# A change to a kernel

A Trainium2 kernel in raw Bass. Each change is traced through the code before it is run; then its result is given, and at the end why.

## The inputs

From the reference program:

~~~python
kernel_name = 'mk_early_fusion_d1_tok_img768_r4_377022'
~~~

The reference program's inputs, by name, type and shape:

~~~text
x: float32 [32, 3, 64, 64]
txt: float32 [32, 32, 192]
L0_tok_gamma: float32 [3840]
L0_tok_beta: float32 [3840]
L0_tok_W: float32 [3840, 192]
L0_tok_b: float32 [192]
L0_attn_w_qkv: float32 [192, 576]
L0_attn_w_proj: float32 [192, 192]
L0_attn_b_proj: float32 [192]
L0_attn_temperature: float32 [12, 1, 1]
L0_ffn_b2: float32 [192]
L0_ffn_W1: int32 [768, 192]
L0_ffn_b1: int32 [768]
L0_ffn_W2: int32 [192, 768]
L0_ffn_gelu_lut: int32 [64]
~~~

## The kernel

This version passes the check below. Parts that the changes do not touch are left out, as marked.

~~~python
import struct
from contextlib import ExitStack
import concourse.bass as bass
from concourse import mybir
ALU = mybir.AluOpType
ACT = mybir.ActivationFunctionType
AX = mybir.AxisListType
F32 = mybir.dt.float32
BF16 = mybir.dt.bfloat16
I32 = mybir.dt.int32
I8 = mybir.dt.int8
ds = bass.ds
P = 128
NB = 32
NTOK = 48
NPATCH = 4
E = 192
EC = 96
C2 = E // EC
T = NTOK // 4
TT = NPATCH
NROW = NB * NTOK
PIX = 16
WIN = PIX + 2
CH = 3
ROWS = CH * WIN
NXM = 6
NA = WIN // NXM
KC = WIN * NXM
NCH = NA * CH
NWIN = WIN * ROWS
CP = 3
NPL = KC + NXM
ROW_SHIFTS = (0, -1, 1)
PATCH_DIM = PIX * PIX * 15
SHIFTS = ((0, 0), (0, -1), (0, 1), (-1, 0), (1, 0))
NS = len(SHIFTS)
ORDER = (0, 1, 2, 3, 4)
ALL, FIRST, REST = range(6), range(3), range(3, 6)
SP_WEIGHTS = ((0, ALL), (2, ALL), (3, REST), (4, ALL))
ACT_WEIGHTS = ((1, ALL), (3, FIRST))
HEADS = 12
D = 16
PAIRS = HEADS // 2
KPAD = 64
SCALE = D ** -0.5
NI = NB // 2
EPS = 1e-5
F = 768
FC = F // P
SIGN = (1, 3, 5)
LUT = 64
GT = 4
NG = T // GT
NORM_ACT = 2
NGT = GT * P
MAGIC = 1.5 * 2.0 ** 23
S_IN = 0.02
M1 = 0.02 * 0.01 / 0.05
S_OUT = 0.01 * 0.01
LUT_SHIFT = 118
ZP_G = 120.0
PIECE_AT = ((0, 4, 2, 5, 1, 3), (0, 3, 1, 4, 2, 5))
PIECE, FIRST_PIECE = 352, (0, 160)
MASK_COPIES = (((0, 4), (2, 5), (1, 3)), ((0, 1), (2, 4), (3, 5)))
def slot_of(head, buf):
    return PIECE_AT[buf][head // 2] * 2 + head % 2
WT_BANKS = (6, 7)
TEXT_AFTER = (0, 0, 0, 8)
TEXT_EARLY = 2
TOGETHER = ((0, 1), (2,), (3,))
BIAS_BETWEEN = ((4,), (5, 6), (7, 8, 9, 10, 11))
Y_BANKS = (0, 1, 3, 7, 0, 1)
B_QT = 2
HID_BANKS = (4, 5, 6, 3, 7)
XT_BANKS = (0, 1, 4)
BIAS_AFTER = {5: (0, 1, 2), 11: (3, 4)}
OUT_BANKS = (0, 1)
B_QA, B_QB, B_S, B_PT, B_O, B_SUM = 0, 1, 2, 6, 7, 2
B_LAST = {NI - 3: 3, NI - 2: 4, NI - 1: 5}
AT_C, AT_V, AT_O = 4 * NTOK, 6 * NTOK, 2 * P
def turned_at(i):
    return B_QA if i == NI - 1 else B_PT
def later(i, n):
    return i >= n
def exists(i):
    return 0 <= i < NI
def placement(s, xm):
    oy, ox = SHIFTS[s]
    a0 = 0 if xm - 1 - ox >= 0 else 1
    x0 = NXM * a0 + xm - 1 - ox
    return x0, a0, (PIX - 1 - x0) // NXM + 1, NXM * (1 + oy) + xm
def bits(value):
    return struct.unpack("<I", struct.pack("<f", value))[0] >> 16
def two_counts(first, second):
    return struct.unpack("<f", struct.pack("<I", bits(second) << 16 | bits(first)))[0]
def build(nc, x, txt, gamma, beta, w_tok, b_tok, w_qkv, w_proj, b_proj, temp, b2, w1, b1, w2, lut, out):
    with ExitStack() as ctx:
        def sb(name, shape, dt=F32):
            return ctx.enter_context(nc.sbuf_tensor(name, shape, dt))
        def sem(name):
            return ctx.enter_context(nc.semaphore(name))
        ps = ctx.enter_context(nc.psum_tensor("ps", [P, 8, 512], F32))
        psb = ps[:, :, :].bitcast(BF16)
        ident = sb("ident", [P, P])
        identb = sb("identb", [P, P], BF16)
        ones = sb("ones", [P, P])
        onesb = sb("onesb", [P, 2, P], BF16)
        zcol = sb("zcol", [P, ROWS])
        place = sb("place", [WIN, NPL])
        row_shift = sb("row_shift", [PIX, WIN + 2])
        own_head = sb("own_head", [P, 2])
        eye = sb("eye", [P, NTOK])
        dheads = sb("dheads", [P, HEADS, NTOK])
        dmask = sb("dmask", [P, 2, HEADS, NTOK])
# ... lines 116 to 122 left out
        eps_in = sb("eps_in", [P, 1])
        mhalf = sb("mhalf", [P, T])
        mean_t = sb("mean_t", [P, TT])
        var_t = sb("var_t", [P, TT])
        rstd_t = sb("rstd_t", [P, TT])
        xt = sb("xt", [KC, TT, NCH, P])
# ... lines 129 to 139 left out
        hn_mem = sb("hn_mem", [P, T * E])
        hn = hn_mem[:, :].rearrange("p (t e) -> p t e", t=T)
        sq = wa_mem[:, 0:TT * NWIN].rearrange("p (b k) -> p b k", b=TT)
        stats = sb("stats", [P, T, 6])
        mv = sb("mv", [P, T, 2])
        var1 = sb("var1", [P, T])
        less_mean = sb("less_mean", [P, T])
        text_off = sb("text_off", [P, T])
        rstd = sb("rstd", [P, T])
        hnt_mem = sb("hnt_mem", [P, C2 * NB * KPAD])
        hnt = hnt_mem[0:EC, :].rearrange("p (c n) -> p c n", c=C2)
# ... lines 151 to 233 left out
        sq_ready = sem("sq_ready")
        sq_summed = sem("sq_summed")
        var_ready = sem("var_ready")
        rstd_ready = sem("rstd_ready")
        xt_ps = sem("xt_ps")
# ... lines 239 to 248 left out
        h_ready = sem("h_ready")
        lnv_ready = sem("lnv_ready")
        lns_ready = sem("lns_ready")
        text_scaled = sem("text_scaled")
        text_mean = sem("text_mean")
        text_ready = sem("text_ready")
        hn_ready = sem("hn_ready")
        hnt_ps = sem("hnt_ps")
# ... lines 257 to 308 left out
        def in_image(t):
            lo, hi = max(0, PIX * t - 1), min(64, PIX * t + PIX + 1)
            return lo - (PIX * t - 1), hi - lo, xs_rows[:, :, lo:hi]
        def window(t):
            at = PIX * t - 1
            parts = {0: ((1, NXM - 1), (NXM, WIN - NXM)), TT - 1: ((0, WIN - NXM), (WIN - NXM, NXM - 1))}.get(t, ((0, WIN),))
            return [(d0, n, xs_rows[:, :, at + d0:at + d0 + n]) for d0, n in parts]
        def of_window(tile, d0, n):
            k = tile.rearrange("p (a k m) -> p k a m", a=NA, m=NXM)
            if n < NXM:
                return k[:, :, d0 // NXM, d0 % NXM:d0 % NXM + n]
            return k[:, :, d0 // NXM:(d0 + n) // NXM]
        def columns(src, n):
            return src if n < NXM else src.rearrange("p k (a m) -> p k a m", m=NXM)
        count_bank = psb[:, 2, 0:NWIN]
        count_rows = count_bank.rearrange("p (k x) -> p k x", x=WIN)
        def acc(ch):
            return ps[0:KC, 5 + (ch - CP) // 2, (ch - CP) % 2 * E:(ch - CP) % 2 * E + E]
        def gb_bank(v):
            return ps[0:WIN, 4 + v, 0:2 * PIX * 15].rearrange("p (k x j) -> p k x j", k=2, x=PIX)
# ... lines 329 to 334 left out
        def squares(t):
            return sq[:, t]
        def load_rows(eng, q):
            lo, hi = max(0, PIX * q - 1), min(64, PIX * q + PIX + 1)
            r0 = lo - (PIX * q - 1)
            eng.wait_ge(halo_zero, 2)
            eng.dma_start(xs_mem[q:P:NPATCH, :].rearrange("p (c r) -> p c r", c=CH)[:, :, r0 * 64:(r0 + hi - lo) * 64],
                          x[:, :, lo:hi, :].rearrange("b c r x -> b c (r x)")).then_inc(x_in, 16)
        def place_weights(eng, s, parts):
            eng.wait_ge(wa_zero[s], 1)
            for xm in parts:
                x0, a0, na, at = placement(s, xm)
                eng.dma_start(wa[at:at + NXM * (PIX - 1) + 1:NXM, s, CH * a0:CH * (a0 + na), :].rearrange("p (a c) e -> p a (c e)", c=CH),
                              w_rows[:, x0:PIX:NXM, s * CH:s * CH + CH, :].rearrange("y x c e -> y x (c e)")).then_inc(w_in[s], 16)
        def hnt_copy(act, t, n):
            act.wait_ge(hnt_ps, n + 1)
            nc.scalar.copy(hnt_tok[:, :, t], ps[0:EC, n % 3, 0:2 * P].rearrange("p (c b q) -> p c b q", c=2, q=4)).then_inc(hnt_ready, 1)
        def layernorm_stats(tiles, then):
            for t in tiles:
                ins = nc.vector.bn_stats(stats[:, t, :], h[:, t])
            then(ins)
            for t in tiles:
                ins = nc.vector.bn_aggr(mv[:, t, :], stats[:, t, :])
            then(ins)
        def normalize(t):
            nc.vector.tensor_scalar(hn[:, t], h[:, t], mv[:, t, 0:1], rstd[:, t:t + 1],
                                    ALU.subtract, ALU.mult).then_inc(hn_ready, 1)
        def turn(pe, t, n):
            if t >= TT:
                pe.wait_ge(text_ready, t - TT + 1)
            else:
                pe.wait_ge(hn_ready, t + 1)
            if n >= 3:
                pe.wait_ge(hnt_ready, n - 2)
            for c in range(C2):
                last = nc.tensor.transpose(ps[0:EC, n % 3, c * P:(c + 1) * P], hn[:, t, c * EC:(c + 1) * EC], ident[:, :])
            last.then_inc(hnt_ps, 1)
        block = ctx.enter_context(nc.Block())
# ... lines 373 to 401 left out
        def _(pool):
            nstep = [0]
            def then(ins):
                nstep[0] += 1
                ins.then_inc(pool_step, 1)
                pool.wait_ge(pool_step, nstep[0])
            gp = nc.gpsimd
            gp.memset(ones[:, :], 1.0).then_inc(ones_ready, 1)
            gp.memset(mhalf[:, :], -0.5)
            then(gp.memset(row_shift[:, :], 0.0))
            gp.affine_select(out=row_shift[:, :], in_=row_shift[:, :], compare_op=ALU.not_equal, fill=1.0,
                             base=2, pattern=[[-1, WIN + 2]], channel_multiplier=1).then_inc(ident_ready, 1)
            gp.memset(wa[:, ORDER[1]], 0.0).then_inc(wa_zero[ORDER[1]], 1)
            gp.memset(gbw[:, :, :, :, :], 0.0).then_inc(gbw_zero, 1)
            then(gp.memset(place[:, :], 0.0))
            gp.affine_select(out=place[:, :], in_=place[:, :], compare_op=ALU.not_equal, fill=1.0,
                             base=NXM, pattern=[[-1, NPL]], channel_multiplier=NXM).then_inc(ident_ready, 1)
            gp.memset(wa[:, ORDER[3]], 0.0).then_inc(wa_zero[ORDER[3]], 1)
            then(gp.memset(ident[:, :], 0.0))
            then(gp.affine_select(out=ident[:, :], in_=ident[:, :], compare_op=ALU.not_equal, fill=1.0,
                                  base=0, pattern=[[-1, P]], channel_multiplier=1))
            gp.memset(onesb[:, 1], 2.0)
            gp.memset(onesb[:, 0], 1.0).then_inc(consts_ready, 1)
            gp.memset(wa[:, ORDER[4]], 0.0).then_inc(wa_zero[ORDER[4]], 1)
            then(gp.memset(eye[:, :], 0.0))
            then(gp.affine_select(out=eye[:, :], in_=eye[:, :], compare_op=ALU.not_equal, fill=1.0,
                                  base=0, pattern=[[-1, NTOK]], channel_multiplier=1))
            then(gp.affine_select(out=eye[:, :], in_=eye[:, :], compare_op=ALU.not_equal, fill=1.0,
                                  base=-KPAD, pattern=[[-1, NTOK]], channel_multiplier=1))
            gp.memset(q_ab[:, :, 4 * NTOK:], 0.0)
            gp.memset(q_c[:, :, 2 * NTOK:], 0.0).then_inc(pads_zero, 1)
            gp.iota(kidx[:, :], pattern=[[1, LUT]], base=0, channel_multiplier=0).then_inc(pads_zero, 1)
            gp.memset(vb[:, :, :, :, :, :, :], 0.0).then_inc(pads_zero, 1)
            gp.memset(hnt[:, :, :].rearrange("p c (b n) -> p c b n", n=KPAD)[:, :, :, NTOK:KPAD], 0.0).then_inc(pads_zero, 1)
            pool.wait_ge(gbp_ready, 1)
            for n, s in enumerate(ORDER):
                pool.wait_ge(w_in[s], 16 * 6)
                scale = gbp[:, 0, s, 0:CP].unsqueeze(2).broadcast_to([KC, CP, E])
                if n == 0:
                    gp.tensor_tensor(we[:, 0:CP], wa[:, s, 0:CP], scale, ALU.mult).then_inc(folded, 1)
                else:
                    if n >= 2:
                        pool.wait_ge(folded, n)
                    gp.tensor_tensor(scaled[:, :, :], wa[:, s, 0:CP], scale, ALU.mult).then_inc(scaled_ready, 1)
                    pool.wait_ge(scaled_ready, n)
                    pool.wait_ge(folded, n)
                    gp.tensor_tensor(we[:, 0:CP], we[:, 0:CP], scaled[:, :, :], ALU.add).then_inc(folded, 1)
            pool.wait_ge(temp_in, 16)
            then(gp.tensor_tensor(dheads[:, :], eye[:, :].unsqueeze(1).broadcast_to([P, HEADS, NTOK]),
                                  tempb[:, :].unsqueeze(2).broadcast_to([P, HEADS, NTOK]), ALU.mult))
            then(gp.tensor_scalar(dheads[:, :], dheads[:, :], -1.0, 1.0, ALU.mult, ALU.add))
            by_pair = dheads[:, :, :].rearrange("p (j e) k -> p j (e k)", e=2)
            for buf in range(2):
                pieces = dmask[:, buf].rearrange("p (j e) k -> p j (e k)", e=2)
                for first, second in MASK_COPIES[buf]:
                    to, then_to = PIECE_AT[buf][first], PIECE_AT[buf][second]
                    gp.tensor_copy(pieces[:, to:then_to + 1:then_to - to], by_pair[:, first:second + 1:second - first]).then_inc(dmask_ready, 1)
            for t in range(TT):
                pool.wait_ge(centred[t], 3)
            gp.memset(pr[:, :, :, NTOK:KPAD], 0.0).then_inc(pads_zero, 1)
            def add_bias(t):
                if t >= TT:
                    pool.wait_ge(text_ready, t - TT + 1)
                else:
                    pool.wait_ge(hn_ready, t + 1)
                gp.tensor_tensor(h[:, t], h[:, t], bp[:, :], ALU.add).then_inc(h_bias, 1)
            pool.wait_ge(bp_in, 16)
            pool.wait_ge(var_ready, 1)
            gp.tensor_tensor(rstd_t[:, :], var_t[:, :], mhalf[:, 0:TT], ALU.pow).then_inc(rstd_ready, 1)
            pool.wait_ge(lnv_ready, 1)
            gp.tensor_tensor(rstd[:, TT:T], var1[:, TT:T], mhalf[:, 0:T - TT], ALU.pow).then_inc(text_scaled, 1)
            pool.wait_ge(text_scaled, 1)
            pool.wait_ge(text_mean, 1)
            gp.tensor_tensor(text_off[:, TT:T], less_mean[:, TT:T], rstd[:, TT:T], ALU.mult).then_inc(text_scaled, 1)
            for n, tiles in enumerate(TOGETHER):
                lo, hi = tiles[0], tiles[-1] + 1
                pool.wait_ge(lnv_ready, n + 2)
                gp.tensor_tensor(rstd[:, lo:hi], var1[:, lo:hi], mhalf[:, 0:hi - lo], ALU.pow).then_inc(lns_ready, 1)
                for t in BIAS_BETWEEN[n]:
                    add_bias(t)
            def shift(i, buf):
                pool.wait_ge(max_ready, i + 1)
                gp.tensor_tensor(sm[:, buf], sm[:, buf],
                                 mx[:, buf].unsqueeze(2).broadcast_to([P, HEADS, NTOK]),
                                 ALU.subtract).then_inc(shifted, 1)
            def divide(i, buf):
                pool.wait_ge(rs_ready, i + 1)
                gp.tensor_tensor(pr[:, i % 4, :, 0:NTOK], pr[:, i % 4, :, 0:NTOK],
                                 rs[:, buf].unsqueeze(2).broadcast_to([P, HEADS, NTOK]),
                                 ALU.mult).then_inc(divided, 1)
            for t in range(TT):
                add_bias(t)
            for i in range(0, NI, 2):
                shift(i, 0)
                if exists(i + 2):
                    shift(i + 1, 1)
                divide(i, 0)
                if exists(i + 2):
                    divide(i + 1, 1)
            pool.wait_ge(cb_ready, 1)
            def add_constant(gi):
                pool.wait_ge(qb_ready, min(gi + 2, NG))
                for t in range(GT * gi, GT * gi + GT):
                    gp.tensor_tensor(h[:, t], h[:, t], cb[:, :], ALU.add).then_inc(h2_bias, 1)
                pool.wait_ge(h2_bias, GT * (gi + 1))
            def add_residual(gi):
                for k in range(2):
                    pool.wait_ge(yo_scaled, 2 * gi + k + 1)
                    r = slice(GT * gi + 2 * k, GT * gi + 2 * k + 2)
                    gp.tensor_tensor(yo[:, r], yo[:, r], h[:, r], ALU.add).then_inc(y_ready, 1)
            add_constant(0)
            add_constant(1)
            add_constant(2)
            add_residual(0)
            add_residual(1)
        @block.scalar
        def _(act):
            a = nc.scalar
            act.dma_start(gb[:, 0], gamma.rearrange("(y k) -> y k", y=PIX)).then_inc(gb_in, 16)
            act.dma_start(gb[:, 1], beta.rearrange("(y k) -> y k", y=PIX)).then_inc(gb_in, 16)
            load_rows(act, 2)
            load_rows(act, 3)
            for s, parts in ACT_WEIGHTS:
                place_weights(act, s, parts)
            act.wait_ge(zcol_ready, 2)
            a.activation(warm[:, :], zcol[:, 0:1], ACT.Exp).then_inc(exp_table, 1)
            def square(t):
                act.wait_ge(centred[t], 3)
                a.square(squares(t).rearrange("p (k a m) -> p k a m", a=NA, m=NXM), of_window(xc[:, t], 0, WIN)).then_inc(sq_ready, 1)
            def centre(t):
                act.wait_ge(mean_ready, t + 1)
                parts = window(t)
                for d0, n, src in parts:
                    a.activation(of_window(xc[:, t], d0, n), columns(src, n), ACT.Identity,
                                 bias=mean_t[:, t:t + 1]).then_inc(centred[t], 3 if len(parts) == 1 else 1)
                if len(parts) == 2:
                    col = 0 if t == 0 else WIN - 1
                    a.activation(of_window(xc[:, t], col, 1), zcol[:, :].unsqueeze(2), ACT.Identity,
                                 bias=mean_t[:, t:t + 1]).then_inc(centred[t], 1)
            def xt_copy(t):
                for c0 in range(0, NCH, 3):
                    j = 3 * t + c0 // 3
                    act.wait_ge(xt_ps, j + 1)
                    a.copy(xt[:, t, c0:c0 + 3, :], ps[0:KC, XT_BANKS[j % 3], 0:3 * P].rearrange("p (c k) -> p c k", c=3)).then_inc(xt_act, 1)
            centre(0)
            centre(1)
            xt_copy(0)
            centre(2)
            xt_copy(1)
            centre(3)
            xt_copy(2)
            xt_copy(3)
            act.wait_ge(folded, 3)
            act.wait_ge(we_ready, 1)
            for t in range(TT):
                square(t)
                if t == 1:
                    act.wait_ge(bpart_ps, 1)
                    a.mul(bpart[:, :], ps[:, 3, 0:E], 1.0 / 32).then_inc(bpart_ready, 1)
            act.wait_ge(brow_ps, 1)
            a.copy(brow[:, :], ps[:, 3, 0:E]).then_inc(brow_ready, 1)
            act.wait_ge(w1_in, 16)
            a.copy(w1b[:, :, :], w1i[:, :, :]).then_inc(w_cast, 1)
            act.wait_ge(w2_in, 16)
            a.copy(w2b[:, :, :], w2i[:, :, :]).then_inc(w_cast, 1)
            act.wait_ge(text_scaled, 2)
            for t in range(TT, T):
                a.activation(hn[:, t], h[:, t], ACT.Identity, bias=text_off[:, t:t + 1], scale=rstd[:, t:t + 1]).then_inc(text_ready, 1)
            for n in range(T):
                hnt_copy(act, n + TT if n < T - TT else n - (T - TT), n)
            def w_copy(u):
                act.wait_ge(wt_ps, u + 1)
                bank = WT_BANKS[u % 2]
                if u < 2:
                    a.copy(w1t[:, :, 3 * u:3 * u + 3, :].rearrange("p c n k -> p n c k"),
                           psb[0:EC, bank, 0:6 * P].rearrange("p (n c k) -> p n c k", n=3, c=C2)).then_inc(wt_ready, 1)
                else:
                    a.mul(w2t[:, u % 2:FC:2, :], psb[:, bank, 0:3 * E].rearrange("p (n e) -> p n e", n=3),
                          0.5 if u % 2 in SIGN else 1.0).then_inc(wt_ready, 1)
            def q_copy(i):
                gp = i // 2 % 2
                act.wait_ge(proj_ps, i + 2)
                if later(i, 4):
                    act.wait_ge(scores_ps, i - 2)
                a.mul(q_ab[:, gp, 0:4 * NTOK], ps[:, B_QA, 0:4 * NTOK], SCALE).then_inc(q_ready, 1)
                a.mul(q_c[:, gp, 0:2 * NTOK], ps[:, B_QA, AT_C:AT_C + 2 * NTOK], SCALE).then_inc(q_ready, 1)
            def v_copy(i):
                act.wait_ge(pv_ps, i + 2)
                if later(i, 4):
                    act.wait_ge(o_ps, i - 2)
                for m in range(2):
                    for eo in range(2):
                        a.copy(vb[KPAD * eo:KPAD * eo + KPAD, i // 2 % 2, :, m, :, eo, 0:D],
                               ps[KPAD * m:KPAD * m + KPAD, B_QA:B_QB + 1, AT_V:AT_V + E].rearrange(
                                   "p b (j e d) -> p e b j d", e=2, d=D)[:, eo]).then_inc(v_ready, 1)
            def exp(i, buf):
                if i == NI - 1:
                    act.wait_ge(shifted_last, 1)
                else:
                    act.wait_ge(shifted, i + 1)
                if later(i, 4):
                    act.wait_ge(pt_ps, 2 * (i - 3))
                a.activation(pr[:, i % 4, :, 0:NTOK], sm[:, buf], ACT.Exp).then_inc(probs_ready, 1)
            def pt_copy(i, buf, parts=(0, 1)):
                if later(i, 2):
                    act.wait_ge(o_ps, i - 1)
                for n in parts:
                    bank, pairs = ((B_PT + 1, slice(4, PAIRS)), (B_PT, slice(0, 4)))[n]
                    act.wait_ge(pt_ps, 2 * i + n + 1)
                    count = pairs.stop - pairs.start
                    a.copy(pt[:, buf, pairs], ps[:, bank, 0:count * P].rearrange("p (j m k) -> p j m k", j=count, m=2)[:, :, :, 0:NTOK]).then_inc(pt_ready, 1)
            def aot_copy(i):
                act.wait_ge(o_ps, i + 1)
                bank, at = (B_LAST[i], 0) if i in B_LAST else (B_O, AT_O)
                o = ps[0:EC, bank, at:at + C2 * 2 * NTOK].rearrange("p (c m k) -> p c m k", c=2, m=2)
                for c in range(C2):
                    a.copy(aot_img[:, c, :, 2 * i:2 * i + 2, :].rearrange("p t m q -> p m t q"),
                           o[:, c].rearrange("p m (t q) -> p m t q", q=4)).then_inc(aot_ready, 1)
# ... lines 620 to 652 left out
            a.copy(wsum[:, :], ps[:, B_SUM, 0:E]).then_inc(wsum_ps, 1)
            a.sqrt(warm[:, :], var1[:, 0:1]).then_inc(sqrt_table, 1)
            n_steps = act.value_load(steps_i[0:1, 0:1], min_val=0, max_val=LUT)
            def ln2_std(gi):
                act.wait_ge(ln2v, gi + 1)
                a.activation(rstd[:, GT * gi:GT * gi + GT], mv[:, GT * gi:GT * gi + GT, 1], ACT.Sqrt,
                             bias=eps_in[:, 0:1], scale=S_IN * S_IN).then_inc(ln2s, 1)
            def ln2_norm(gi):
                act.wait_ge(rq_ready, 2 * (gi + 1))
                if gi >= 2:
                    act.wait_ge(qb_ready, gi - 1)
                for k in range(NORM_ACT):
                    t = GT * gi + k
                    a.activation(q8[:, gi % 2, k], h[:, t], ACT.Identity, bias=bq[:, t:t + 1],
                                 scale=rq[:, t:t + 1]).then_inc(qn_ready, 1)
            def widen(gi):
                act.wait_ge(qn_dve, (GT - NORM_ACT) * (gi + 1))
                act.wait_ge(qn_ready, NORM_ACT * (gi + 1))
                if gi >= 2:
                    act.wait_ge(qt_ps, gi - 1)
                a.copy(qb[:, gi % 2], q8[:, gi % 2]).then_inc(qb_ready, 1)
            def qt_copy(gi):
                act.wait_ge(qt_ps, gi + 1)
                if gi >= 2:
                    act.wait_ge(f1_ps, FC * (gi - 1))
                a.copy(qt[:, gi % 2], psb[0:EC, B_QT, :].rearrange("p (c k) -> p c k", c=2)).then_inc(qt_ready, 1)
            def signs(gi, chunks=SIGN):
                for n in chunks:
                    job = FC * gi + n
                    act.wait_ge(f1_ps, job + 1)
                    if gi >= 2:
                        act.wait_ge(f2_ps, 2 * (gi - 1))
                    with act.If(n_steps < 2):
                        a.activation(g[:, gi % 2, n, :], ps[:, HID_BANKS[job % len(HID_BANKS)], :], ACT.Sign,
                                     bias=afast[:, n:n + 1]).then_inc(g_act, 1)
            def scale_out(gi, halves=(0, 1)):
                for k in halves:
                    act.wait_ge(f2_ps, 2 * gi + k + 1)
                    r = slice(GT * gi + 2 * k, GT * gi + 2 * k + 2)
                    a.activation(yo[:, r], ps[:, OUT_BANKS[k], 0:2 * E].rearrange("p (t e) -> p t e", t=2), ACT.Copy,
                                 scale=sfin[:, 0:1]).then_inc(yo_scaled, 1)
            ln2_std(0)
            ln2_norm(0)
# ... lines 696 to 719 left out
        def _(dve):
            v = nc.vector
            nstep = [0]
            def then(ins):
                nstep[0] += 1
                ins.then_inc(dve_step, 1)
                dve.wait_ge(dve_step, nstep[0])
            v.memset(xs[:, :, 0, :], 0.0).then_inc(halo_zero, 1)
            v.memset(xs[:, :, WIN - 1, :], 0.0).then_inc(halo_zero, 1)
            v.memset(zcol[:, :], 0.0).then_inc(zcol_ready, 1)
            v.memset(eps_in[:, :], S_IN * S_IN * EPS).then_inc(zcol_ready, 1)
            v.memset(wa[:, ORDER[0]], 0.0).then_inc(wa_zero[ORDER[0]], 1)
            v.memset(wa[:, ORDER[2]], 0.0).then_inc(wa_zero[ORDER[2]], 1)
# ... lines 733 to 737 left out
                last = count[:, :, rows, WIN // 2 - 1:WIN // 2]
                if low:
                    v.memset(last, two_counts(high, low)).then_inc(count_ready, 1)
                else:
                    v.memset(last.bitcast(I32), bits(high)).then_inc(count_ready, 1)
            dve.wait_ge(gbw_zero, 1)
            for s, (oy, ox) in enumerate(SHIFTS):
                dve.wait_ge(gb_ps, ROW_SHIFTS.index(oy) + 1)
                v.tensor_copy(gbw[:, :, s, 1 + ox:1 + ox + PIX, :],
                              gb_bank(ROW_SHIFTS.index(oy))[:, :, :, s * CH:s * CH + CH]).then_inc(gbw_ready, 1)
            dve.wait_ge(consts_ready, 1)
            v.tensor_copy(identb[:, :], ident[:, :]).then_inc(dve_consts, 1)
            v.tensor_reduce(own_head[:, :], ident[:, :].rearrange("p (g e x) -> p e g x", e=2, x=D),
                            AX.XY, ALU.add).then_inc(dve_consts, 1)
            dve.wait_ge(gbp_ps, 1)
            v.tensor_copy(gbp[:, :, :, :], ps[0:KC, 3, 0:2 * NS * NCH].rearrange("p (k s c) -> p k s c", k=2, s=NS)).then_inc(gbp_ready, 1)
            dve.wait_ge(count_ready, 9)
            dve.wait_ge(x_in, 16 * NPATCH)
            for t in range(TT):
                d0, n, src = in_image(t)
                if t:
                    dve.wait_ge(mean_ready, t)
                v.scalar_tensor_tensor(junk[:, :].rearrange("p (k x) -> p k x", x=WIN)[:, :, d0:d0 + n], src, -1.0 / PATCH_DIM,
                                       count_rows[:, :, d0:d0 + n], ALU.mult, ALU.mult,
                                       accum_out=mean_t[:, t:t + 1]).then_inc(mean_ready, 1)
            def variance(t):
                dve.wait_ge(sq_ready, t + 1)
                v.scalar_tensor_tensor(squares(t), squares(t), 1.0, count_bank, ALU.mult, ALU.mult,
                                       accum_out=var_t[:, t:t + 1]).then_inc(sq_summed, 1)
            def fold(n, s):
                dve.wait_ge(w_in[s], 16 * 6)
                for ch in range(CP, NCH):
                    scale = gbp[:, 0, s, ch:ch + 1]
                    if n == 0:
                        ins = v.tensor_scalar(acc(ch), wa[:, s, ch], scale, None, ALU.mult)
                    else:
                        ins = v.scalar_tensor_tensor(we[:, ch] if n == NS - 1 else acc(ch), wa[:, s, ch], scale, acc(ch), ALU.mult, ALU.add)
                    if n == NS - 1:
                        ins.then_inc(we_ready, 1)
                    elif ch == NCH - 1:
                        then(ins)
            dve.wait_ge(gbp_ready, 1)
            for n in range(NS):
                fold(n, ORDER[n])
            dve.wait_ge(txt_in, 16)
            for t in range(TT, TT + TEXT_EARLY):
                v.bn_stats(stats[:, t, :], h[:, t])
            for t in range(TT):
                variance(t)
            for t in range(TT + TEXT_EARLY, T):
                ins = v.bn_stats(stats[:, t, :], h[:, t])
            then(ins)
            dve.wait_ge(sq_summed, TT)
            v.tensor_scalar(var_t[:, :], var_t[:, :], 1.0 / PATCH_DIM, EPS, ALU.mult, ALU.add).then_inc(var_ready, 1)
            for t in range(TT, T):
                ins = v.bn_aggr(mv[:, t, :], stats[:, t, :])
            then(ins)
            v.tensor_scalar(less_mean[:, TT:T], mv[:, TT:T, 0], -1.0, None, ALU.mult).then_inc(text_mean, 1)
            v.tensor_scalar(var1[:, TT:T], mv[:, TT:T, 1], EPS, None, ALU.add).then_inc(lnv_ready, 1)
            def steps_of_table(part):
                if part == 0:
                    dve.wait_ge(lut_in, 16)
                    dve.wait_ge(b1_in, 16)
                    dve.wait_ge(pads_zero, 5)
                    v.tensor_copy(b1f[:, :], b1i[:, :])
                    v.tensor_copy(kf[:, :], kidx[:, :])
                    then(v.tensor_copy(lf[:, :], lutb[:, :]))
                    v.memset(df[:, 0:1], 0.0)
                    v.tensor_tensor(df[:, 1:LUT], lf[:, 1:LUT], lf[:, 0:LUT - 1], ALU.subtract)
                    v.tensor_tensor(lcol[:, 2:3], lf[:, LUT - 1:LUT], lf[:, 0:1], ALU.subtract)
                    then(v.tensor_scalar(th0[:, :], kf[:, :], 250.0, -250.0 * LUT_SHIFT - 125.0, ALU.mult, ALU.add))
                    then(v.tensor_scalar(thr[:, :], th0[:, :], M1, MAGIC, ALU.mult, ALU.add))
                if part == 1:
                    then(v.tensor_scalar(thr[:, :], thr[:, :], MAGIC - LUT_SHIFT, None, ALU.subtract))
                    then(v.tensor_tensor(thr[:, :], thr[:, :], kf[:, :], ALU.is_lt))
                    then(v.tensor_tensor(thr[:, :], thr[:, :], th0[:, :], ALU.add))
                if part == 2:
                    then(v.tensor_scalar(nz[:, :], df[:, :], 0.0, None, ALU.not_equal))
                    then(v.tensor_reduce(lcol[:, 0:1], nz[:, :], AX.X, ALU.add))
                if part == 3:
                    then(v.tensor_tensor(nz[:, :], nz[:, :], thr[:, :], ALU.mult))
                    then(v.tensor_reduce(lcol[:, 1:2], nz[:, :], AX.X, ALU.add))
                    then(v.tensor_copy(steps_i[:, :], lcol[:, 0:1]))
                if part == 4:
                    then(v.tensor_scalar(tfast[:, :], b1f[:, :], -1.0, lcol[:, 1:2], ALU.mult, ALU.add))
                    v.tensor_scalar(afast[:, :], tfast[:, :], -1.0, 0.5, ALU.mult, ALU.add)
                    v.tensor_tensor(tall[:, :, :], thr[:, :].unsqueeze(1).broadcast_to([P, FC, LUT]),
                                    b1f[:, :].unsqueeze(2).broadcast_to([P, FC, LUT]), ALU.subtract)
                if part == 5:
                    then(v.tensor_scalar(lcol[:, 3:4], lcol[:, 0:1], 1.5, None, ALU.is_gt))
                    v.tensor_scalar(lcol[:, 4:5], lcol[:, 2:3], -1.0, 1.0, ALU.mult, ALU.add)
                    then(v.tensor_scalar(lcol[:, 5:6], lcol[:, 3:4], -0.5, 0.5, ALU.mult, ALU.add))
                if part == 6:
                    v.tensor_tensor(lcol[:, 6:7], lcol[:, 4:5], lcol[:, 3:4], ALU.mult)
                    then(v.tensor_tensor(lcol[:, 7:8], lcol[:, 5:6], lcol[:, 2:3], ALU.mult))
                    v.tensor_scalar(sfin[:, :], lcol[:, 6:7], lcol[:, 2:3], S_OUT, ALU.add, ALU.mult)
                    then(v.tensor_scalar(cbf[:, :], lcol[:, 7:8], lf[:, 0:1], ZP_G, ALU.add, ALU.add))
                    then(v.tensor_scalar(cbf[:, :], cbf[:, :], S_OUT, None, ALU.mult))
            dve.wait_ge(brow_ready, 1)
            dve.wait_ge(rstd_ready, 1)
            def patch_rows(n):
                tiles = TOGETHER[n]
                lo, hi = tiles[0], tiles[-1] + 1
                for t in tiles:
                    dve.wait_ge(tok_ps, t + 1)
                    v.scalar_tensor_tensor(h[:, t], ps[:, 4 + t, 0:E], rstd_t[:, t:t + 1], brow[:, :],
                                           ALU.mult, ALU.add).then_inc(h_ready, 1)
                dve.wait_ge(h_ready, hi)
                layernorm_stats(tiles, then)
                v.tensor_scalar(var1[:, lo:hi], mv[:, lo:hi, 1], EPS, None, ALU.add).then_inc(lnv_ready, 1)
            def normalize_rows(n):
                dve.wait_ge(lns_ready, n + 1)
                for t in TOGETHER[n]:
                    normalize(t)
# ... lines 852 to 858 left out
            def own_keys(i):
                dve.wait_ge(proj_ps, i + 2)
                if later(i, 4):
                    dve.wait_ge(scores_ps, i - 2)
                for keys, at, n in ((ks_ab[:, i // 2 % 2].rearrange("p b m n k -> p (b m) n k"), 0, 4), (ks_c[:, i // 2 % 2], AT_C, 2)):
                    v.tensor_tensor(keys, ps[:, B_QB, at:at + n * NTOK].rearrange("p (m k) -> p m k", m=n).unsqueeze(2).broadcast_to([P, n, 2, NTOK]),
                                    own_head[:, :].unsqueeze(1).unsqueeze(3).broadcast_to([P, n, 2, NTOK]), ALU.mult).then_inc(k_ready, 1)
            def mask(i, buf):
                dve.wait_ge(scores_ps, i + 2 - buf)
                if later(i, 2):
                    dve.wait_ge(probs_ready, i - 1)
                v.tensor_tensor(sm[:, buf].rearrange("p (j e) k -> p j (e k)", e=2),
                                ps[:, B_S:B_S + 5, :].rearrange("p b k -> p (b k)")[:, FIRST_PIECE[buf]:FIRST_PIECE[buf] + PAIRS * PIECE].rearrange(
                                    "p (j k) -> p j k", j=PAIRS)[:, :, 0:2 * NTOK],
                                dmask[:, buf].rearrange("p (j e) k -> p j (e k)", e=2), ALU.mult).then_inc(masked, 1)
            def row_max(i, buf):
                dve.wait_ge(masked, i + 1)
                v.tensor_reduce(mx[:, buf], sm[:, buf], AX.X, ALU.max).then_inc(max_ready, 1)
            def row_sum(i, buf):
                dve.wait_ge(probs_ready, i + 1)
                if later(i, 2):
                    dve.wait_ge(divided, i - 1)
                v.tensor_reduce(rs[:, buf], pr[:, i % 4, :, 0:NTOK], AX.X, ALU.add).then_inc(summed, 1)
                dve.wait_ge(summed, i + 1)
                v.reciprocal(rs[:, buf], rs[:, buf]).then_inc(rs_ready, 1)
            dve.wait_ge(dve_consts, 2)
            def shift_last():
                dve.wait_ge(max_ready, NI)
                v.tensor_tensor(sm[:, 1], sm[:, 1], mx[:, 1].unsqueeze(2).broadcast_to([P, HEADS, NTOK]), ALU.subtract).then_inc(shifted_last, 1)
            def divide_last():
                rows = pr[:, (NI - 1) % 4, :, 0:NTOK]
                dve.wait_ge(rs_ready, NI)
                v.tensor_tensor(rows, rows, rs[:, 1].unsqueeze(2).broadcast_to([P, HEADS, NTOK]), ALU.mult).then_inc(divided_last, 1)
# ... lines 892 to 916 left out
            dve.wait_ge(b2_in, 16)
            v.scalar_tensor_tensor(cb[:, :], wsum[:, :], cbf[:, 0:1], b2b[:, :], ALU.mult, ALU.add).then_inc(cb_ready, 1)
            n_steps = dve.value_load(steps_i[0:1, 0:1], min_val=0, max_val=LUT)
            dve.wait_ge(h_bias, T)
            def residual(u):
                r = slice(2 * u, 2 * u + 2)
                dve.wait_ge(y_ps, u + 1)
                v.tensor_tensor(h[:, r], h[:, r], ps[:, Y_BANKS[u], 0:2 * E].rearrange("p (t e) -> p t e", t=2),
                                ALU.add).then_inc(h2_ready, 1)
            def statistics(u):
                dve.wait_ge(h2_ready, u + 1)
                for t in range(2 * u, 2 * u + 2):
                    v.bn_stats(stats[:, t, :], h[:, t]).then_inc(stats_ready, 1)
            def variances(gi):
                dve.wait_ge(stats_ready, GT * (gi + 1))
                for t in range(GT * gi, GT * gi + GT):
                    ins = v.bn_aggr(mv[:, t, :], stats[:, t, :])
                ins.then_inc(ln2v, 1)
            def factors(gi):
                r = slice(GT * gi, GT * gi + GT)
                dve.wait_ge(ln2s, gi + 1)
                then(v.reciprocal(rq[:, r], rstd[:, r]))
                v.scalar_tensor_tensor(bq[:, r], mv[:, r, 0], -1.0, rq[:, r], ALU.mult, ALU.mult).then_inc(rq_ready, 2)
                dve.wait_ge(rq_ready, 2 * (gi + 1))
            def normalize_last(gi):
                if gi >= 2:
                    dve.wait_ge(qb_ready, gi - 1)
                for k in range(NORM_ACT, GT):
                    t = GT * gi + k
                    v.tensor_scalar(q8[:, gi % 2, k], h[:, t], rq[:, t:t + 1], bq[:, t:t + 1],
                                    ALU.mult, ALU.add).then_inc(qn_dve, 1)
            def steps_of(gi, chunks=range(FC)):
                for n in chunks:
# ... lines 950 to 959 left out
                    with dve.If(n_steps > 1):
# ... lines 961 to 964 left out
                        with dve.Fori(1, LUT) as k:
                            v.tensor_scalar(gtmp[:, :], acc, tall[:, n, ds(k, 1)], df[:, ds(k, 1)],
                                            ALU.is_ge, ALU.mult).then_inc(gen_step, 1)
                            dve.wait_ge(gen_step, 2 * k + base)
                            v.tensor_tensor(gacc[:, :], gacc[:, :], gtmp[:, :], ALU.add).then_inc(gen_step, 1)
                            dve.wait_ge(gen_step, 2 * k + (base + 1))
                        v.tensor_scalar(g[:, gi % 2, n, :], gacc[:, :], 1.0 if mine else 2.0, None,
                                        ALU.mult).then_inc(done, 1)
                        dve.wait_ge(done, count_of + 1)
# ... lines 974 to 977 left out
            def finish(gi):
                dve.wait_ge(h2_bias, GT * (gi + 1))
                for k in range(2):
                    r = slice(GT * gi + 2 * k, GT * gi + 2 * k + 2)
                    dve.wait_ge(f2_ps, 2 * gi + k + 1)
                    v.scalar_tensor_tensor(yo[:, r], ps[:, OUT_BANKS[k], 0:2 * E].rearrange("p (t e) -> p t e", t=2),
                                           sfin[:, 0:1], h[:, r], ALU.mult, ALU.add).then_inc(y_last, 1)
            residual(0)
            statistics(0)
# ... lines 987 to 1011 left out
        def _(pe):
            mm = nc.tensor.matmul
            tr = nc.tensor.transpose
            def keep_clock(n, bank):
                for _ in range(n):
                    mm(ps[:, bank, 0:P], ones[:, :], ones[:, :], start=True, stop=True)
# ... lines 1018 to 1033 left out
            def turn_windows(j):
                t, c0 = j // 3, j % 3 * 3
                pe.wait_ge(centred[t], 3)
                if j >= 3:
                    pe.wait_ge(xt_act, j - 2)
                for k in range(3):
                    last = tr(ps[0:KC, XT_BANKS[j % 3], k * P:(k + 1) * P], xc[:, t, (c0 + k) * KC:(c0 + k + 1) * KC], ident[:, :])
                last.then_inc(xt_ps, 1)
            def bias_row(n):
                s = ORDER[n]
                pe.wait_ge(w_in[s], 16 * 6)
                for ch in range(NCH):
                    j = (n * NCH + ch) % 4
                    last = mm(ps[32 * j:32 * j + 32, 3, 0:E], gbp[:, 1, s, ch:ch + 1].broadcast_to([KC, 32]), wa[:, s, ch],
                              start=(n == 0 and ch < 4), stop=(n == NS - 1 and ch >= NCH - 3),
                              tile_position=(0, 32 * j), skip_group_check=True)
                if n == NS - 1:
                    pe.wait_ge(btok_in, 16)
                    j = NS * NCH % 4
                    mm(ps[32 * j:32 * j + 32, 3, 0:E], ones[0:1, 0:32], btok[:, :], start=False, stop=True,
                       tile_position=(0, 32 * j), skip_group_check=True).then_inc(bpart_ps, 1)
            pe.wait_ge(consts_ready, 1)
            pe.wait_ge(gbp_ready, 1)
            for j in range(3 * TT):
                turn_windows(j)
                for n in BIAS_AFTER.get(j, ()):
                    bias_row(n)
            def turn_weights(u):
                if u >= 2:
                    pe.wait_ge(wt_ready, u - 1)
                bank = WT_BANKS[u % 2]
                for k in range(3):
                    for c in range(C2):
                        if u < 2:
                            last = tr(psb[0:EC, bank, (2 * k + c) * P:(2 * k + c + 1) * P], w1b[:, 3 * u + k, c * EC:(c + 1) * EC], identb[:, :])
                        else:
                            last = tr(psb[:, bank, k * E + c * EC:k * E + (c + 1) * EC], w2b[:, c, 2 * k + u % 2:F:FC], identb[0:EC, 0:EC])
                last.then_inc(wt_ps, 1)
            def tokens(t):
                for ch in (*range(CP, NCH), *range(CP)):
                    if t == 0 and ch == 0:
                        pe.wait_ge(folded, NS)
                    last = mm(ps[:, 4 + t, 0:E], xt[:, t, ch], we[:, ch], start=(ch == CP), stop=(ch == CP - 1))
                last.then_inc(tok_ps, 1)
            pe.wait_ge(xt_act, TT * 3 - 2)
            keep_clock(3, XT_BANKS[0])
            pe.wait_ge(xt_act, TT * 3)
            pe.wait_ge(we_ready, NCH - CP)
            turned = 0
            for t in range(TT):
                tokens(t)
                for n in range(turned, turned + TEXT_AFTER[t]):
                    turn(pe, n + TT, n)
                turned += TEXT_AFTER[t]
                if t == 0:
                    pe.wait_ge(bpart_ready, 1)
                    mm(ps[:, 3, 0:E], ones[:, :], bpart[:, :], start=True, stop=True).then_inc(brow_ps, 1)
            pe.wait_ge(brow_ready, 1)
            for t in range(TT):
                turn(pe, t, T - TT + t)
                keep_clock((0, 0, 0, 2)[t], 3)
            pe.wait_ge(wqkv_in, 16 * 4)
            pe.wait_ge(hnt_ready, T)
            pe.wait_ge(pads_zero, 5)
            def images(c, i, n):
                return hnt[:, c, i * 2 * KPAD:i * 2 * KPAD + n * KPAD].rearrange("p (m k) -> p m k", m=n)[:, :, 0:NTOK]
            def project(i):
                if later(i, 2):
                    pe.wait_ge(q_ready, i)
                    pe.wait_ge(k_ready, i)
                if later(i, 4):
                    pe.wait_ge(v_ready, 2 * (i - 2))
                for bank, at in ((B_QA, P), (B_QB, P + KPAD)):
                    for c in range(C2):
                        for b in range(2):
                            mm(ps[KPAD * b:KPAD * b + KPAD, bank, AT_C:AT_C + 2 * NTOK], wqkv[:, c, at:at + KPAD], images(c, i + b, 2),
                               start=(c == 0), stop=(c == 1), tile_position=(0, KPAD * b))
                for bank, at in ((B_QA, 0), (B_QB, 2 * P)):
                    for c in range(C2):
                        last = mm(ps[:, bank, 0:4 * NTOK], wqkv[:, c, at:at + P], images(c, i, 4), start=(c == 0), stop=(c == 1))
                last.then_inc(proj_ps, 2)
            def project_values(i):
                pe.wait_ge(q_ready, min(i + 4, NI))
                pe.wait_ge(k_ready, min(i + 4, NI))
                if later(i, 2):
                    pe.wait_ge(v_ready, 2 * i)
                for b in range(2):
                    for c in range(C2):
                        last = mm(ps[:, B_QA + b, AT_V:AT_V + E], hnt[:, c, (i + b) * P:(i + b + 1) * P], wqkv[:, c, 2 * E:3 * E],
                                  start=(c == 0), stop=(c == 1))
                last.then_inc(pv_ps, 2)
            def scores(i):
                gp = i // 2 % 2
                pe.wait_ge(q_ready, i + 2)
                pe.wait_ge(k_ready, i + 2)
                if later(i, 2):
                    pe.wait_ge(masked, i)
# ... lines 1131 to 1219 left out
            def out_proj(u):
                if Y_BANKS[u] in Y_BANKS[:u]:
                    pe.wait_ge(h2_ready, Y_BANKS.index(Y_BANKS[u]) + 1)
                for t in range(2):
                    tile = 2 * u + t
                    for c in range(C2):
                        last = mm(ps[:, Y_BANKS[u], t * E:(t + 1) * E], aot[:, c, tile * P:(tile + 1) * P], wp[:, c],
                                  start=(c == 0), stop=(c == 1))
                last.then_inc(y_ps, 1)
            def turn_q(gi):
                pe.wait_ge(qb_ready, gi + 1)
                if gi >= 1:
                    pe.wait_ge(qt_ready, gi)
                for c in range(C2):
                    for k in range(GT):
                        last = tr(psb[0:EC, B_QT, (GT * c + k) * P:(GT * c + k + 1) * P],
                                  qb[:, gi % 2, k, c * EC:(c + 1) * EC], identb[:, :])
                last.then_inc(qt_ps, 1)
            def wait_steps(gi, n):
                mine = [k for k in range(FC) if (k in SIGN) == (n in SIGN)]
                pe.wait_ge(g_act if n in SIGN else g_dve, len(mine) * gi + mine.index(n) + 1)
            def ffn_in(gi, chunks=range(FC)):
                pe.wait_ge(qt_ready, gi + 1)
                for n in chunks:
                    job = FC * gi + n
                    if job >= len(HID_BANKS):
                        wait_steps(*divmod(job - len(HID_BANKS), FC))
                    elif HID_BANKS[job] in Y_BANKS:
                        pe.wait_ge(h2_ready, T // 2 - Y_BANKS[::-1].index(HID_BANKS[job]))
                    for c in range(C2):
                        last = mm(ps[:, HID_BANKS[job % len(HID_BANKS)], :], w1t[:, c, n], qt[:, gi % 2, c, :],
                                  start=(c == 0), stop=(c == 1))
                    last.then_inc(f1_ps, 1)
            def ffn_out(gi, halves=(0, 1)):
                pe.wait_ge(h2_ready, 6)
                pe.wait_ge(g_dve, (FC - len(SIGN)) * (gi + 1))
                pe.wait_ge(g_act, len(SIGN) * (gi + 1))
                for k in halves:
                    if gi >= 1:
                        pe.wait_ge(yo_scaled, 2 * (gi - 1) + k + 1)
                    for t in range(2):
                        for n in range(FC):
                            last = mm(ps[:, OUT_BANKS[k], t * E:(t + 1) * E], g[:, gi % 2, n, (2 * k + t) * P:(2 * k + t + 1) * P],
                                      w2t[:, n], start=(n == 0), stop=(n == FC - 1))
                    last.then_inc(f2_ps, 1)
# ... lines 1265 to 1283 left out
_INS = ["x", "txt", "L0_tok_gamma", "L0_tok_beta", "L0_tok_W", "L0_tok_b", "L0_attn_w_qkv", "L0_attn_w_proj",
        "L0_attn_b_proj", "L0_attn_temperature", "L0_ffn_b2", "L0_ffn_W1", "L0_ffn_b1", "L0_ffn_W2",
        "L0_ffn_gelu_lut"]
def kernel(**inputs):
# ... lines 1288 to 1293 left out
    for name in _INS:
        a = _np.ascontiguousarray(inputs[name])
        arrays[f"in_{name}"] = a
        args.append(nc.dram_tensor(f"in_{name}", a.shape, _mybir.dt.from_np(a.dtype), kind="ExternalInput").ap())
    args.append(nc.dram_tensor("out_h", (NB, NTOK, E), F32, kind="ExternalOutput").ap())
# ... lines 1299 to 1302 left out
~~~

## The check

Each version is built for the chip and then run in the instruction-level simulator with its race detector on. The run must end, and the outputs must be finite and agree with the reference within bounds. A version can fail by a data race, a semaphore race, a deadlock, NaN or inf, wrong values, a read of memory that it has not written, or a refusal by the build. The simulator fills memory that was never written with NaN and refuses most reads of bytes that still belong to an earlier tile.

## Change 1, to the kernel above

~~~diff
--- before.py
+++ after.py
@@ -67,7 +67,6 @@
     return PIECE_AT[buf][head // 2] * 2 + head % 2
 WT_BANKS = (6, 7)
 TEXT_AFTER = (0, 0, 0, 8)
-TEXT_EARLY = 2
 TOGETHER = ((0, 1), (2,), (3,))
 BIAS_BETWEEN = ((4,), (5, 6), (7, 8, 9, 10, 11))
 Y_BANKS = (0, 1, 3, 7, 0, 1)
@@ -446,6 +445,11 @@
                     pool.wait_ge(scaled_ready, n)
                     pool.wait_ge(folded, n)
                     gp.tensor_tensor(we[:, 0:CP], we[:, 0:CP], scaled[:, :, :], ALU.add).then_inc(folded, 1)
+            pool.wait_ge(lnv_ready, 1)
+            gp.tensor_tensor(rstd[:, TT:T], var1[:, TT:T], mhalf[:, 0:T - TT], ALU.pow).then_inc(text_scaled, 1)
+            pool.wait_ge(text_scaled, 1)
+            pool.wait_ge(text_mean, 1)
+            gp.tensor_tensor(text_off[:, TT:T], less_mean[:, TT:T], rstd[:, TT:T], ALU.mult).then_inc(text_scaled, 1)
             pool.wait_ge(temp_in, 16)
             then(gp.tensor_tensor(dheads[:, :], eye[:, :].unsqueeze(1).broadcast_to([P, HEADS, NTOK]),
                                   tempb[:, :].unsqueeze(2).broadcast_to([P, HEADS, NTOK]), ALU.mult))
@@ -468,11 +472,6 @@
             pool.wait_ge(bp_in, 16)
             pool.wait_ge(var_ready, 1)
             gp.tensor_tensor(rstd_t[:, :], var_t[:, :], mhalf[:, 0:TT], ALU.pow).then_inc(rstd_ready, 1)
-            pool.wait_ge(lnv_ready, 1)
-            gp.tensor_tensor(rstd[:, TT:T], var1[:, TT:T], mhalf[:, 0:T - TT], ALU.pow).then_inc(text_scaled, 1)
-            pool.wait_ge(text_scaled, 1)
-            pool.wait_ge(text_mean, 1)
-            gp.tensor_tensor(text_off[:, TT:T], less_mean[:, TT:T], rstd[:, TT:T], ALU.mult).then_inc(text_scaled, 1)
             for n, tiles in enumerate(TOGETHER):
                 lo, hi = tiles[0], tiles[-1] + 1
                 pool.wait_ge(lnv_ready, n + 2)
@@ -560,13 +559,13 @@
                     a.mul(bpart[:, :], ps[:, 3, 0:E], 1.0 / 32).then_inc(bpart_ready, 1)
             act.wait_ge(brow_ps, 1)
             a.copy(brow[:, :], ps[:, 3, 0:E]).then_inc(brow_ready, 1)
+            act.wait_ge(text_scaled, 2)
+            for t in range(TT, T):
+                a.activation(hn[:, t], h[:, t], ACT.Identity, bias=text_off[:, t:t + 1], scale=rstd[:, t:t + 1]).then_inc(text_ready, 1)
             act.wait_ge(w1_in, 16)
             a.copy(w1b[:, :, :], w1i[:, :, :]).then_inc(w_cast, 1)
             act.wait_ge(w2_in, 16)
             a.copy(w2b[:, :, :], w2i[:, :, :]).then_inc(w_cast, 1)
-            act.wait_ge(text_scaled, 2)
-            for t in range(TT, T):
-                a.activation(hn[:, t], h[:, t], ACT.Identity, bias=text_off[:, t:t + 1], scale=rstd[:, t:t + 1]).then_inc(text_ready, 1)
             for n in range(T):
                 hnt_copy(act, n + TT if n < T - TT else n - (T - TT), n)
             def w_copy(u):
@@ -780,20 +779,18 @@
             for n in range(NS):
                 fold(n, ORDER[n])
             dve.wait_ge(txt_in, 16)
-            for t in range(TT, TT + TEXT_EARLY):
-                v.bn_stats(stats[:, t, :], h[:, t])
-            for t in range(TT):
-                variance(t)
-            for t in range(TT + TEXT_EARLY, T):
+            for t in range(TT, T):
                 ins = v.bn_stats(stats[:, t, :], h[:, t])
             then(ins)
-            dve.wait_ge(sq_summed, TT)
-            v.tensor_scalar(var_t[:, :], var_t[:, :], 1.0 / PATCH_DIM, EPS, ALU.mult, ALU.add).then_inc(var_ready, 1)
             for t in range(TT, T):
                 ins = v.bn_aggr(mv[:, t, :], stats[:, t, :])
             then(ins)
+            v.tensor_scalar(var1[:, TT:T], mv[:, TT:T, 1], EPS, None, ALU.add).then_inc(lnv_ready, 1)
             v.tensor_scalar(less_mean[:, TT:T], mv[:, TT:T, 0], -1.0, None, ALU.mult).then_inc(text_mean, 1)
-            v.tensor_scalar(var1[:, TT:T], mv[:, TT:T, 1], EPS, None, ALU.add).then_inc(lnv_ready, 1)
+            for t in range(TT):
+                variance(t)
+            dve.wait_ge(sq_summed, TT)
+            v.tensor_scalar(var_t[:, :], var_t[:, :], 1.0 / PATCH_DIM, EPS, ALU.mult, ALU.add).then_inc(var_ready, 1)
             def steps_of_table(part):
                 if part == 0:
                     dve.wait_ge(lut_in, 16)
~~~

### Trace

1. The diff, hunk by hunk.
- Constant `TEXT_EARLY` is removed; its only printed uses are in the vector block.
- Pool: the text block (`rstd[:, TT:T]`, `text_off[:, TT:T]`, waits on `lnv_ready` 1, `text_scaled` 1, `text_mean` 1, two increments of `text_scaled`) moves from after `rstd_t` to just after the weight folds.
- Scalar: the eight text `activation`s into `hn[:, 4..11]` move ahead of the `w1b`/`w2b` casts.
- Vector: all eight text `bn_stats`, the `bn_aggr`s, `var1` and `less_mean` now stand before the `variance` loop and `var_ready`; `var1` now precedes `less_mean`.

2. Is `TEXT_EARLY` used elsewhere? Printed lines show only `range(TT, TT + TEXT_EARLY)` and `range(TT + TEXT_EARLY, T)`, both removed. No printed use remains.

3. Deadlock: what does the vector text block need? `dve.wait_ge(txt_in, 16)` and the five folds, both already ahead of it. `then(ins)` waits only on `dve_step`. So `lnv_ready` reaches 1 and `text_mean` 1 without any wait on Pool beyond `gbp_ready`/`w_in`. Pool's `lnv_ready` 1 is therefore met. Its next waits, `temp_in` and `centred`, come from DMA and scalar. Vector then runs `variance(t)`, waiting on `sq_ready` t+1.

4. Does scalar reach `square` without the text? It waits `folded` 3 and `we_ready` 1. Pool issues five folds before the text block, so `folded` reaches 5; `we_ready` comes from the last vector fold. Squares proceed, and `bpart_ps`, `brow_ps` follow.
`brow_ps` is issued by the tensor engine after `tokens(0)`, which waits `folded` 5 and `we_ready` 6. `TEXT_AFTER[0]` is 0, so no text turn precedes it. Scalar then waits `text_scaled` 2, met by Pool independently of `brow_ready`. No cycle appears.

5. Tensor: after `tokens(3)`, `turn(pe, n+4, n)` for n 0..7 waits `text_ready` n+1, and from n=3 `hnt_ready` n-2. Scalar issues all eight activations, then the casts on `w1_in`/`w2_in`, then `hnt_copy`. The casts wait for DMAs on queues partly left out; previously they also preceded `hnt_copy`, so this dependence is not new.

6. Semaphore values of `lnv_ready`: 1 from text `var1`, then `patch_rows(0)` gives 2, (1) 3, (2) 4. Pool's loop waits n+2 = 2, 3, 4. All increments stay on vector in that order. `text_mean` is waited separately, so the swap with `less_mean` is covered: `text_off` reads `less_mean` only after `text_mean` 1.

7. Same-engine reads. The Trainium skill's VectorE page says a same-engine read after write is not safe without a semaphore. Formerly `then(ins)` followed the last `bn_stats`; now again, covering all eight because the engine's queue is strict FIFO. The `bn_aggr`s of 4..11 follow that wait, then `then(ins)`, then `var1` and `less_mean` read `mv`. Closed.
`variance(t)` accumulates into `var_t`; `sq_summed` 4 is waited before the `tensor_scalar`, and its increments are four in all. Closed.

8. The hidden order: who waited on `var_ready` and gained cover for something else? Previously `lnv_ready` 1 implied all variances done. Now Pool's text operations run with squares in flight. They touch `rstd`, `var1`, `mhalf`, `less_mean`, `text_off`: none in `wa_mem`, where `sq` lies. `mhalf` was written on Pool early with no own increment; the next `then` on `row_shift` and many later waits order it. `rstd[:, TT:T]` is written on Pool, read after `text_scaled` 1, which is waited.

9. `sq` overlays `wa_mem[:, 0:TT*NWIN]`, 4 × 972 = 3888 columns. Scalar squares overwrite `wa` at slots read by Pool, vector and tensor; `folded` 3 and `we_ready` 1 guard them, unchanged. Does `hn_mem` or `h` alias anything still busy earlier? `hn_mem` is its own tensor, named by `sb`-like lines with the maker omitted for some neighbours; the printed `hn_mem = sb(...)` shows separate storage. Tenants that might view `hn_mem` lie in omitted lines and cannot be judged.

10. Does anything write `h[:, 4..11]` sooner? Pool's `add_bias(t)` waits `text_ready` t-3, which follows the scalar read; vector's `bn_stats` read is ordered through `lnv_ready` and `text_scaled`. That add still sits after `lnv_ready` 2. `hn` for text is first read by tensor after `text_ready`. Closed.

11. Pool's `rstd_t` waits `var_ready`, then gives `rstd_ready`; vector waits `brow_ready` and then `rstd_ready`. Pool's preceding `centred` and `bp_in` waits need nothing from that vector point. Scalar's `brow_ready` precedes its text wait. Closed.

12. Race on `text_scaled`: 1 is met by the first increment only, since the second is issued after the wait. Scalar's 2 covers both. The riskiest new access is the scalar read of `text_off`, closed by `act.wait_ge(text_scaled, 2)`. No printed line yields a fault; the forecast is a pass, with the left-out lines as the residue.

Verdict before the run: it passes the check (chance of passing: 88 in 100).

### Result

The version failed with a data race.

~~~text
PsumBankConflict: PSUM bank conflict (core 0): PE WRITE(ps) and the earlier DVE READ(ps) both use PSUM bank 2, partitions 0-31, and nothing orders them: the earlier instruction is DVE instruction #79 and engine PE is only synchronized with DVE instructions through #75.
Prior Instruction I-900 : DVE TensorScalarPtr wait:S[sq_ready]>=4 out=[dt.float32@wa_mem_set+2916:[[8640, 128], [1, 972]], dt.float32@var_t_set+3:[[4, 128], [1, 1]]] in=[dt.float32@wa_mem_set+2916:[[8640, 128], [1, 972]], 1, dt.bfloat16@ps_set+2048:[[8192, 128], [1, 972]]] op0=AluOpType.mult reverse0=False op1=AluOpType.mult reverse1=False apply_transpose=False is_tensor_scalar_addr=False is_scalar_tensor_tensor=True is_tensor_tensor_scan=False negate_second_output=False  update:S[sq_summed]++1
Current Instruction I-2094 :  PE Matmult wait:S[text_ready]>=3 out=[dt.float32@ps_set+1024:[[4096, 96], [1, 128]]] in=[dt.float32@ident_set:[[128, 128], [1, 128]], dt.float32@hn_mem_set+1152:[[2304, 128], [1, 96]]] start_tensor_calc=True stop_tensor_calc=True is_transpose=True tile_size=(128, 128) tile_position=(0, 0) 
~~~

## Trying a fix

In the message PE writes `ps` bank 2 in the matmult waiting on `text_ready` 3: `turn` with n = 2, since `n % 3` is 2. The DVE read is #79, waiting on `sq_ready` 4: `variance(3)`, whose `count_bank` is `psb[:, 2, 0:NWIN]`. Before the change, the text `var1` that raises `lnv_ready` to 1 followed all four `variance` calls, so the chain through `text_scaled` and `text_ready` covered those reads. Moving the `variance` loop below `var1` and `less_mean` removed that cover; PE is synchronized only through #75, likely `less_mean`. A repair that keeps both in bank 2 must order the first text turn into bank 2 after all four count reads. Waiting for `sq_summed` at n = 2 supplies exactly that and keeps the text statistics early. Banks 0 and 1 hold no counts; later bank 2 turns follow on PE.

~~~diff
--- before.py
+++ after.py
@@ -366,4 +366,6 @@
             if n >= 3:
                 pe.wait_ge(hnt_ready, n - 2)
+            if n == 2:
+                pe.wait_ge(sq_summed, TT)
             for c in range(C2):
                 last = nc.tensor.transpose(ps[0:EC, n % 3, c * P:(c + 1) * P], hn[:, t, c * EC:(c + 1) * EC], ident[:, :])
~~~

`sq_summed` receives exactly four increments, one per `variance` on DVE, so a wait for `TT` covers every read of `count_bank`. The squares need `folded`, `we_ready` and `bpart_ps`, all supplied before the text turns, so no cycle should form. `hnt_copy` of bank 2 follows PE's turn and is covered too. The remaining risk is storage shared in left-out lines, or a left-out wait that also relied on the old position of `lnv_ready`; a pass is likely. Chance of passing: 88 in 100.

The patched version passed the check.

The run confirms that the wait at n = 2 closes the conflict; the patched version was not run on a chip. It cures the fault: turns 0 and 1, in banks 0 and 1, stay free of the variances. It gives up only the overlap of turn 2, and of what the tensor engine issues after it, with those reads, and the text block stays early. Waiting at the same line for `var_ready` 1 would order as much, plus the short `var_t` scaling.

## Why change 1 failed

The deciding rule is in the message and on the Trainium skill's PSUM page: two engines must not use one bank and quadrant at the same time, whatever they read or write there. Before the change `dve.wait_ge(sq_summed, TT)` stood ahead of the increment that Pool's text block waits for. That page says the chip does not arbitrate and colliding reads mostly return wrong data, so a chip run in which the two overlap would be harmed (not run).

The trace in hindsight. Step 8 asked the right question, what cover the old `lnv_ready` had given, then checked only SBUF names: `rstd`, `var1`, `mhalf`, `less_mean`, `text_off`. It did not follow `text_ready` on to the tensor engine or list the other operand of `variance`, `count_bank`. Step 5 treated `turn` purely as semaphore counts and did not work out its bank. Step 10 closed the turn by its read of `hn` alone and ignored its write to PSUM. Setting `psb[:, 2, 0:NWIN]` beside `ps[0:EC, n % 3, ...]` would have shown the pair.

Step 12's claim that no printed line yields a fault is false: `count_bank`, `variance` and `turn` are all printed.

Two smaller slips did not decide the result. Step 3 names `gbp_ready` and `w_in` as waits on Pool, but vector itself signals the first and the weight DMAs the second; vector's printed waits on Pool before its text block are `gbw_zero` and `consts_ready`. Step 9 credits `folded` 3 and `we_ready` 1 with guarding the tensor engine's reads of `wa` too, but they cover Pool and vector; the `bias_row` reads of slots 0 to 2 come after turn 5 by `BIAS_AFTER`, and scalar's later `xt_ps` waits cover them.

To carry over. When a signal is moved ahead of other work on its engine, list every PSUM bank that work still reads or writes, and check each later read or write of those banks by another engine that relied on the signal, through indices such as `n % 3` too.
